# A change to a kernel

A Trainium2 kernel in raw Bass. Each change is traced through the code before it is run; then its result is given, and at the end why.

## The inputs

From the reference program:

~~~python
kernel_name = 'mk_flamingo_gated_d2_seqx_r8_30edf2'
~~~

The reference program's inputs, by name, type and shape:

~~~text
x: float32 [8, 256, 256]
ctx_1024: float32 [8, 64, 128]
g_xattn: float32 [2]
g_ffn: float32 [2]
L0_xattn_Wq: float32 [256, 2048]
L0_xattn_Wk: float32 [128, 2048]
L0_xattn_Wv: float32 [128, 2048]
L0_xattn_Wo: float32 [2048, 256]
L0_xattn_gq: float32 [128]
L0_xattn_gk: float32 [128]
L0_ffn_router_weight: float32 [64, 256]
L0_ffn_e_bias: float32 [64]
L0_ffn_w_gate: float32 [64, 256, 88]
L0_ffn_w_up: float32 [64, 256, 88]
L0_ffn_w_down: float32 [64, 88, 256]
L0_ffn_sh_gate: float32 [256, 88]
L0_ffn_sh_up: float32 [256, 88]
L0_ffn_sh_down: float32 [88, 256]
L1_xattn_Wq: float32 [256, 256]
L1_xattn_bq: float32 [256]
L1_xattn_Wk: float32 [128, 256]
L1_xattn_bk: float32 [256]
L1_xattn_Wv: float32 [128, 256]
L1_xattn_bv: float32 [256]
L1_xattn_Wkv_dca: float32 [128, 512]
L1_xattn_bkv_dca: float32 [512]
L1_xattn_qn_w: float32 [16]
L1_xattn_qn_b: float32 [16]
L1_xattn_kn_w: float32 [16]
L1_xattn_kn_b: float32 [16]
L1_xattn_kn_dca_w: float32 [16]
L1_xattn_kn_dca_b: float32 [16]
L1_xattn_Wo: float32 [256, 256]
L1_xattn_bo: float32 [256]
L1_ffn_gate_weight: float32 [8, 256]
L1_ffn_gate_up_weights: float32 [8, 352, 256]
L1_ffn_down_weights: float32 [8, 256, 176]
L1_ffn_shared_gate_up: float32 [704, 256]
L1_ffn_shared_down: float32 [256, 352]
~~~

## The kernel

This version passes the check below. Parts that the changes do not touch are left out, as marked.

~~~python
from contextlib import ExitStack
import concourse.bass as bass
from concourse import mybir
F32 = mybir.dt.float32
F32R = mybir.dt.float32r
I32 = mybir.dt.int32
ACT = mybir.ActivationFunctionType
ALU = mybir.AluOpType
AX = mybir.AxisListType
P = 128
B, SQ, DIM = 8, 256, 256
SKV, CDIM = 64, 128
T = B * SQ
NT = T // P
G = 4
NG = NT // G
C = DIM // P
H0, D0 = 16, 128
E0, I0, K0 = 64, 88, 8
CAP = 128
NA = 2
ROW = DIM + E0
# ... lines 23 to 32 left out
        self.banks, self.full, self.free = banks, full, free
    def end(self):
        return RingEnd(self)
class RingEnd:
    def __init__(self, ring):
        self.ring, self.base, self.even, self.k = ring, 0, 0, 0
    def at(self, before, each=0, i=0):
        assert each % 2 == 0
        self.base, self.even, self.k = before + each * i, before % 2, 0
    def _take(self):
        pos, bank = self.base + self.k, self.ring.banks[(self.even + self.k) % len(self.ring.banks)]
# ... lines 44 to 54 left out
    def evacuated(self, eng, back=1):
        eng.wait_ge(self.ring.free, self.base + self.k - back + 1)
    def skip(self, n):
        self.k += n
class Chain:
    def __init__(self, eng, sem):
        self.eng, self.sem, self.base, self.k = eng, sem, 0, 0
    def at(self, base):
        self.base, self.k = base, 0
    def add(self, ins):
        ins.then_inc(self.sem, 1)
        self.k += 1
        return self.k
    def wait(self, k=None):
        self.eng.wait_ge(self.sem, self.base + (self.k if k is None else k))
def flamingo(nc, a, out, stages=4):
    with ExitStack() as ctx:
        def sb(name, shape, dt=F32, scope=ctx):
            return scope.enter_context(nc.sbuf_tensor(name, shape, dt))
        def sem(name):
            return ctx.enter_context(nc.semaphore(name))
# ... lines 76 to 78 left out
        t_ring = Ring([bank[4], bank[5]], sem("t_full"), sem("t_free"))
# ... lines 80 to 101 left out
        rwT = sb("rwT", [P, C, E0])
        e_bias = sb("e_bias", [P, E0])
        sh_gu = sb("sh_gu", [P, C, 2 * I0])
        sh_dn = sb("sh_dn", [I0, DIM])
        before = sb("before", [P, 8, 8])
        key_base = sb("key_base", [P, NT])
        zeros = sb("zeros", [P, ROW])
        cand = sb("cand", [P, CAP])
        lists = sb("lists", [P, 2 * E0])
        taken = sb("taken", [P, E0])
        keep = sb("keep", [P, E0])
        late = sb("late", [P, E0])
        reversal = sb("reversal", [P, P])
        slotsT = sb("slotsT", [P, E0])
        spare = sb("spare", [P, E0])
        src_idx = sb("src_idx", [P, E0], I32)
        dst_idx = sb("dst_idx", [P, E0], I32)
# ... lines 119 to 149 left out
        xw = sb("xw", [P, 2, G, ROW], scope=rows)
        acc_rows = sb("acc_rows", [P, 2, NA, G, DIM], scope=rows)
        route_t = acc_rows[:].rearrange("p b n j d -> p (b n) (j d)")
        sigs = route_t[:, 3, 512:1024].rearrange("p (b n) -> p b n", b=2)
        keys2 = route_t[:, 2, 0:512].rearrange("p (j h e) -> p j h e", j=G, h=2)
        part = [route_t[:, n // 4, (n % 4) * 256:(n % 4 + 1) * 256] for n in range(16)]
        keyT = sb("keyT", [P, T // 2], scope=rows)
        rows.close()
        gu_hi = sb("gu_hi", [P, 2 * G * ROW + 2 * NA * G * DIM + T // 2 + 2 * DIM], F32R)[:, 0:C * 5 * 4 * F1].rearrange(
# ... lines 159 to 161 left out
        sh_h = sb("sh_h", [I0, NG, G * P], scope=second)
        w_gu = sb("w_gu", [P, 4, 2, C, 2 * I0], scope=second)
        w_dn = sb("w_dn", [I0, 4, 2, DIM], scope=second)
        xg = sb("xg", [P, 4, 2, ROW], scope=second)
# ... lines 166 to 216 left out
        table = nc.dram_tensor("table", (T + 1, ROW), F32, kind="Internal").ap()
        acc = [nc.dram_tensor(f"acc{n}", (T + CAP, DIM), F32, kind="Internal").ap() for n in range(NA)]
# ... lines 219 to 237 left out
        xnT_rounded = sem("xnT_rounded")
        xnT_ready = sem("xnT_ready")
        q_norm = sem("q_norm")
        n_copied = sem("n_copied")
        shifted = sem("shifted")
        exp_done = sem("exp_done")
        attn_ready = sem("attn_ready")
        o_full = sem("o_full")
        o_read = sem("o_read")
        stored = sem("stored")
        done1 = {e: sem(f"done1_{e}") for e in ("pe", "act", "dve", "pool")}
        r_loaded = sem("r_loaded")
        r_const = sem("r_const")
        zero_ready = sem("zero_ready")
        zeroed = sem("zeroed")
        table_stored = sem("table_stored")
        key_ready = sem("key_ready")
        rows_ready = sem("rows_ready")
        slot_chain = sem("slot_chain")
        slots_ready = sem("slots_ready")
        reversal_ready = sem("reversal_ready")
        list_step = sem("list_step")
        idx_ready = sem("idx_ready")
        idx_now = sem("idx_now")
        w_loaded = [sem(f"w_loaded{q}") for q in range(4)]
        xg_loaded = [sem(f"xg_loaded{q}") for q in range(4)]
        acc_added = [sem(f"acc_added{n}") for n in range(NA)]
        y_full = sem("y_full")
        y_ready = sem("y_ready")
        acc_loaded = [sem(f"acc_loaded{q}") for q in range(2)]
        acc_used = sem("acc_used")
        w3_loaded = sem("w3_loaded")
# ... lines 270 to 290 left out
        Q_PREP, Q_STEP = 4, 20
        S_PREP, S_STEP = 8, 16
        T_PREP, T_STEP = 8, 16
        T_HEADS = 8
        Q2, S2, T2 = Q_STEP * NG, S_PREP + S_STEP * NG, T_STEP * NG
        QR, SR, TR, TRF = 2, 2, 4, 3
        Q3, S3, T3 = Q2 + QR * NG, S2 + SR * NG, T2 + TR * NG + 3
        NQ = E0 // 8
# ... lines 299 to 306 left out
        def _(sp):
            sp.dma_start(x[:, 0:G, :], x_d[:, 0:G, :]).then_inc(x_loaded, 16)
            sp.dma_start(ctx_rows[:], ctx_d[0:P, :]).then_inc(ctx_loaded, 16)
            sp.dma_start(wk[:], a["L0_xattn_Wk"]).then_inc(wk_loaded, 16)
            wo_d = a["L0_xattn_Wo"].rearrange("(h p) n -> p h n", p=P)
            sp.dma_start(wvT[:], a["L0_xattn_WvT"]).then_inc(wv_loaded, 16)
            sp.dma_start(wo[:, 0:H0 // 2], wo_d[:, 0:H0 // 2]).then_inc(wo_loaded[0], 16)
            sp.dma_start(wq[:], a["L0_xattn_Wq"].rearrange("(c p) n -> p c n", p=P)).then_inc(wq_loaded, 16)
            sp.dma_start(wo[:, H0 // 2:H0], wo_d[:, H0 // 2:H0]).then_inc(wo_loaded[1], 16)
            sp.dma_start(x[:, G:NT, :], x_d[:, G:NT, :]).then_inc(x_rest_loaded, 16)
            for m in range(1, NG):
                sp.wait_ge(t_ring.full, 2 if m == 1 else T_PREP + 2 if m == 2 else
                           T_PREP + T_STEP * (m - 2) - T_HEADS + 2)
                sp.dma_start(ctx_rows[:], ctx_d[m * P:(m + 1) * P, :]).then_inc(ctx_loaded, 16)
            sp.wait_ge(zero_ready, 1)
            for n in range(NA):
                sp.dma_start(acc[n].rearrange("(p k) d -> p k d", p=P),
                             zeros[:, 0:DIM].unsqueeze(1).to_broadcast([P, (T + CAP) // P, DIM])).then_inc(zeroed, 16)
            sp.dma_start(table[T:T + 1, :], zeros[0:1, 0:ROW]).then_inc(table_stored, 16)
            table_d = table[0:T, :].rearrange("(n p) r -> p n r", p=P)
            with sp.Fori(0, NG) as i:
                sp.wait_ge(rows_ready, i + 1)
                sp.dma_start(table_d[:, bass.ds(G * i, G), :], xw[:, i % 2]).then_inc(table_stored, 16)
            def load_experts(i, q):
                sp.dma_start(w_gu[:, q], gu_d[:, bass.ds(8 * i + 2 * q, 2)]).then_inc(w_loaded[q], 16)
                sp.dma_start(w_dn[:, q], dn_d[:, bass.ds(8 * i + 2 * q, 2)]).then_inc(w_loaded[q], 16)
            gu_d = a["L0_ffn_w_gu"].rearrange("e (c p) n -> p e c n", p=P)
            dn_d = a["L0_ffn_w_down"].rearrange("e p n -> p e n")
            for e in done1.values():
                sp.wait_ge(e, 1)
            for q in range(4):
                load_experts(0, q)
            for dst, src in ((wq1[:], a["L1_xattn_Wq"].rearrange("(c p) n -> p c n", p=P)),
                             (wo1[:], a["L1_xattn_Wo"].rearrange("(c p) n -> p c n", p=P)),
                             (wkv1[:, 0, :], a["L1_kv_main"]), (wkv1[:, 1, :], a["L1_xattn_Wkv_dca"]),
                             (bq1[:], a["L1_xattn_bq"].partition_broadcast(P)),
                             (bo1[:], a["L1_xattn_bo"].unsqueeze(0)),
                             (norm_cols[:], a["L1_norm_cols"])):
                sp.dma_start(dst, src).then_inc(w3_loaded, 16)
            for b0 in (0, SKV):
                sp.dma_start(bkv1[b0:b0 + MAIN, :], a["L1_bkv_main"].partition_broadcast(MAIN)).then_inc(w3_loaded, 16)
                sp.dma_start(bkv1[b0 + MAIN:b0 + SKV, :], a["L1_xattn_bkv_dca"].partition_broadcast(
                    SKV - MAIN)).then_inc(w3_loaded, 16)
            sp.dma_start(ctx_rows[:], ctx_d[0:P, :]).then_inc(ctx_loaded, 16)
            with sp.Fori(1, NQ) as i:
                for q in range(4):
                    sp.wait_ge(y_full, 4 * i + q - 3)
                    load_experts(i, q)
            for n in range(NA):
                sp.wait_ge(acc_added[n], 16 * 4 * NQ)
            def load_sums(i):
                for n in range(NA):
                    sp.dma_start(acc_rows[:, i % 2, n], acc[n][i * G * P:(i + 1) * G * P, :].rearrange(
# ... lines 360 to 362 left out
            def next_context(i):
                sp.wait_ge(t_ring.full, T4 + 1 if i is first_group else T4 + TF + TA * (i - 1) + 1)
                sp.dma_start(ctx_rows[:], ctx_d[(i + 1) * P:(i + 2) * P, :] if i is first_group else
                             ctx_d[bass.ds((i + 1) * P, P), :]).then_inc(ctx_loaded, 16)
            first_group = 0
            for i in range(2, NG):
                sp.wait_ge(acc_used, NA * (i - 1))
                load_sums(i)
            next_context(0)
            sp.dma_start(gu1[:], a["L1_gu"].rearrange("(c p) e g n -> p c e g n", p=P)).then_inc(w4_loaded, 16)
            full = (FC - 1) * P
            sp.dma_start(dn1[:, 0:FC - 1, :], a["L1_down"][0:full, :].rearrange("(f p) n -> p f n", p=P)).then_inc(
                w4_loaded, 16)
            sp.dma_start(dn1[0:W1 - full, FC - 1, :], a["L1_down"][full:W1, :]).then_inc(w4_loaded, 16)
            sp.dma_start(gate1[:], a["L1_gateT"].rearrange("(c p) e -> p c e", p=P)).then_inc(w4_loaded, 16)
            with sp.Fori(1, NG - 1) as i:
                next_context(i)
            for i in range(NG):
                sp.wait_ge(o_read, 2 + 3 * NT + G * (i + 1))
                sp.dma_start(out_d[:, G * i:G * (i + 1), :], x[:, G * i:G * (i + 1), :]).then_inc(stored, 16)
            sp.wait_ge(stored, 16 * NG)
        @block.gpsimd
        def _(pool):
            pool.memset(ident[:], 0.0).then_inc(ident_zero, 1)
            pool.wait_ge(ident_zero, 1)
# ... lines 388 to 394 stand in the diff
            pool.wait_ge(ident_zero, 2)
            pool.affine_select(out=before[:], in_=before[:], compare_op=ALU.is_gt, fill=0.0,
                               base=0, pattern=[[1, 8], [-1, 8]], channel_multiplier=0).then_inc(r_const, 1)
            pool.affine_select(out=ident[:], in_=ident[:], compare_op=ALU.not_equal, fill=1.0,
                               base=0, pattern=[[-1, P]], channel_multiplier=1).then_inc(const_ready, 1)
            pool.wait_ge(reversal_ready, 1)
            pool.affine_select(out=reversal[:], in_=reversal[:], compare_op=ALU.not_equal, fill=1.0,
                               base=1 - P, pattern=[[1, P]], channel_multiplier=1).then_inc(reversal_ready, 1)
            def split_squares(i):
                for h in range(H0):
                    pool.wait_ge(q2_ready, H0 * i + h + 1)
                    pool.tensor_tensor(q2_lo[:, h % 3, :], q2[h % 2], q2_hi[:, h % 3, :],
                                       ALU.subtract).then_inc(q2_split, 1)
            with pool.Fori(0, NG) as i:
                split_squares(i)
            pool.drain().then_inc(done1["pool"], 1)
            def gather(i, q):
                pool.sem_inc(pool_wait_done, 1)
                for e in range(2):
                    pool.indirect_dma_start(xg[:, q, e, :], None, table, bass.IndirectOffsetOnAxis(
                        ap=src_now[:, q, e:e + 1], axis=0)).then_inc(xg_loaded[q], 16)
            def scatter(i, q):
                pool.wait_ge(y_ready, 4 * i + q + 1)
                for e in range(2):
                    if not (i is first_step and q == 0):
                        pool.wait_ge(acc_added[e], 16 * (4 * i + q))
                    pool.sem_inc(pool_wait_done, 1)
                    pool.indirect_dma_start(acc[e], bass.IndirectOffsetOnAxis(ap=dst_now[:, q, e:e + 1], axis=0),
                                            y[:, q, e, :], None, compute_op=ALU.add).then_inc(acc_added[e], 16)
            for e in ("pe", "act", "dve"):
                pool.wait_ge(done1[e], 1)
            pool.memset(head_mask[:], 1.0).then_inc(mask_step, 1)
            pool.wait_ge(mask_step, 1)
            pool.affine_select(out=head_mask[:], in_=head_mask[:], compare_op=ALU.is_ge, fill=0.0, base=0,
                               pattern=[[-D1, 8]], channel_multiplier=1).then_inc(mask_step, 1)
            pool.wait_ge(mask_step, 2)
            pool.affine_select(out=head_mask[:], in_=head_mask[:], compare_op=ALU.is_ge, fill=0.0, base=D1 - 1,
                               pattern=[[D1, 8]], channel_multiplier=-1).then_inc(mask_step, 1)
            pool.wait_ge(mask_step, 3)
            pool.memset(ctx1T[:], 0.0).then_inc(mask_step, 1)
            pool.wait_ge(table_stored, 16 * (NG + 1))
            pool.wait_ge(zeroed, 16 * NA)
            for q in range(3):
                pool.wait_ge(idx_now, q + 1)
                gather(0, q)
            def experts(i, last):
                for q in range(4):
                    if not (last and q):
                        pool.wait_ge(idx_now, 4 * i + q + 4)
                        gather(i, (q + 3) % 4)
                    scatter(i, q)
            first_step = 0
            experts(first_step, False)
            with pool.Fori(1, NQ - 1) as i:
                experts(i, False)
            experts(NQ - 1, True)
            first_group = 0
            def key_blocks(i):
                pool.wait_ge(t_ring.free, T4 + TA * i + (2 if i is first_group else 4))
                for b in range(2):
                    for c in range(C):
                        pool.tensor_tensor(
                            k_blocks[:, b, c], k1T[:, c, b * SKV:(b + 1) * SKV].unsqueeze(1).to_broadcast([P, 8, SKV]),
                            head_mask[:].unsqueeze(2).to_broadcast([P, 8, SKV]), ALU.mult).then_inc(k_blocks_ready, 1)
            key_blocks(0)
            with pool.Fori(1, NG - 1) as i:
# ... lines 461 to 463 left out
        def _(dve):
# ... lines 465 to 474 left out
            def inverse_root(y_, v, n):
# ... lines 476 to 478 left out
                ch.add(dve.tensor_scalar(y_.bitcast(I32), y_.bitcast(I32), -1.0, float(0x5F3759DF), ALU.mult,
                                         ALU.add))
                ch.wait()
                for _ in range(3):
                    ch.add(dve.tensor_tensor(t, y_, y_, ALU.mult))
                    ch.wait()
                    ch.add(dve.scalar_tensor_tensor(out=t, in0=t, scalar=-0.5, in1=v, op0=ALU.mult, op1=ALU.mult))
                    ch.wait()
                    ch.add(dve.scalar_tensor_tensor(out=y_, in0=t, scalar=1.5, in1=y_, op0=ALU.add, op1=ALU.mult))
                    ch.wait()
            ROOT_CHAIN = 11
            def over_head(v, n=D1):
                return v.unsqueeze(2).to_broadcast([P, v.shape[1], n])
# ... lines 492 to 504 left out
            def row_apply(i):
                for j in range(G):
                    dve.tensor_scalar(xn[:, j, :], x[:, G * i + j, :], mv[:, j, 0:1], rstd[:, j:j + 1],
                                      ALU.subtract, ALU.mult).then_inc(xn_ready, 1)
# ... lines 509 to 512 left out
            NORMED_CHAIN = 2 * G + 1 + ROOT_CHAIN
# ... lines 514 to 517 left out
            def key_norm(back):
                qr.evacuated(dve, back)
                ch.add(dve.tensor_tensor(ksq[:], ksb[:], ksb[:], ALU.mult))
# ... lines 521 to 523 left out
                ch.add(dve.tensor_scalar(kstat[:, 0, :], kstat[:, 0, :], 1.0 / D0, EPS0, ALU.mult, ALU.add))
                ch.wait()
                inverse_root(kstat[:, 1, :], kstat[:, 0, :], H0)
                dve.tensor_tensor(ksb[:], ksb[:], over_head(kstat[:, 1, :], D0), ALU.mult).then_inc(kn_ready, 1)
            def over(v):
                return v.unsqueeze(2).to_broadcast([P, H0, SKV])
            def residual(m, j, i=None, gate=0, one_bank=False):
                dve.wait_ge(o_full, G * m + j + 1)
                i = m if i is None else i
                xj = x[:, G * i + j, :]
                dve.scalar_tensor_tensor(out=xj, in0=o_banks[0 if one_bank else j % 2][:, 0:DIM],
                                         scalar=gates[:, gate:gate + 1], in1=xj, op0=ALU.mult,
                                         op1=ALU.add).then_inc(o_read, 1)
            KEY_CHAIN, ROOTS_CHAIN, SOFT_CHAIN = 3 + ROOT_CHAIN, 1 + ROOT_CHAIN, 4 * G
            PREP_CHAIN = 3 + NORMED_CHAIN + KEY_CHAIN
            STEP_CHAIN = NORMED_CHAIN + KEY_CHAIN + ROOTS_CHAIN + SOFT_CHAIN
            def softmax_pieces(i, par):
                def tile(j):
                    return raw[:, par, j, :].rearrange("p (h k) -> p h k", h=H0)
                def by_norm(j):
                    ch.add(dve.tensor_tensor(tile(j), tile(j), over(rq[:, j * H0:(j + 1) * H0]), ALU.mult))
# ... lines 545 to 558 left out
                def divide(j, before):
                    if before is not None:
                        dve.wait_ge(t_ring.full, before)
                    dve.tensor_tensor(prob.rearrange("p (h k) -> p h k", h=H0), tile(j),
                                      over(small[:, j, 1, 0:H0]), ALU.mult).then_inc(attn_ready, 1)
# ... lines 564 to 568 left out
            dve.scalar_tensor_tensor(out=gscale[:], in0=gqk[:, 0:1], scalar=float(D0) ** -0.5,
                                     in1=gqk[:, 1:2], op0=ALU.mult, op1=ALU.mult).then_inc(gqk_ready, 1)
# ... lines 571 to 580 left out
            def step(i, first_, last):
# ... lines 582 to 584 left out
                t0 = T_PREP + T_STEP * i - T_HEADS + (0 if last else 2)
# ... lines 586 to 593 left out
                for h in range(H0):
                    dve.tensor_copy(qT[:, h % 3, :], qr.read(dve)[:]).then_inc(q_ring.free, 1)
                    if not first_:
                        run = pieces.get(h, ())
                        for piece, j in zip(run[0::2], run[1::2]):
                            if piece is divide:
# ... lines 600 to 613 left out
                ch.add(dve.tensor_scalar(qvar[:], n_bank[:, 0:G * H0], 1.0 / D0, EPS0, ALU.mult, ALU.add))
# ... lines 615 to 618 left out
                ch.wait()
                inverse_root(rq[:], qvar[:], G * H0)
                assert first_ or last or ch.k == STEP_CHAIN, (ch.k, STEP_CHAIN)
            dve.wait_ge(gates_ready, 1)
            dve.wait_ge(x_rest_loaded, 16)
            step(0, True, False)
            with dve.Fori(1, NG - 1) as i:
                step(i, False, False)
            step(NG - 1, False, True)
            normed(0, EPS0)
            first_group = 0
            def shared_product(i):
                qr.at(Q2, QR, i)
# ... lines 632 to 638 stand in the diff
            by_norm, maximum, shift, sums, divide = softmax_pieces(NG - 1, (NG - 1) % 2)
            T_LAST = T2 - T_HEADS + TRF
            for j in range(G):
                by_norm(j)
                maximum(j)
                shift(j)
                if j:
                    sums(j - 1)
                    divide(j - 1, T_LAST + 2 * (j - 1) if j > 1 else None)
                if j > 1:
                    residual(NG - 1, j - 2, one_bank=True)
                if j == 2:
                    shared_product(0)
# ... lines 652 to 654 left out
            def tiles(v, n=E0):
                return v.rearrange("p (j e) -> p j e", j=G)
            def group_max(dst, v):
                return dve.tensor_reduce(dst, v.rearrange("p (g e) -> p g e", e=8), AX.X, ALU.max)
            def wide(v, n=8):
                return v.unsqueeze(2).to_broadcast([P, v.shape[1], n])
            def by8(v):
                return v.rearrange("p (g e) -> p g e", e=8)
            def rank_below(dst, v, count, t0, t1):
                a0 = v.unsqueeze(2).to_broadcast([P, G, 8, 8])
                a1 = v.unsqueeze(3).to_broadcast([P, G, 8, 8])
                r0, r1 = (t.rearrange("p (j g k) -> p j g k", j=G, g=8) for t in (t0, t1))
                ch.add(dve.tensor_tensor(r0, a0, a1, ALU.is_gt))
                ch.add(dve.tensor_tensor(r1, a0, a1, ALU.is_ge))
                ch.wait()
                ch.add(dve.tensor_tensor(r1, r1, before[:].unsqueeze(1).to_broadcast([P, G, 8, 8]), ALU.mult))
                ch.wait()
                ch.add(dve.tensor_tensor(t0, t0, t1, ALU.max))
                ch.wait()
                ch.add(dve.tensor_reduce(t1[:, 0:8 * G], by8(t0), AX.X, ALU.add))
                ch.wait()
                ch.add(dve.tensor_scalar(dst, t1[:, 0:8 * G], count - 0.5, None, ALU.is_lt))
                ch.wait()
# ... lines 678 to 693 stand in the diff
                top, sums = part[11][:, 0:32], part[11][:, 32:32 + G]
                ch.add(dve.tensor_tensor(tiles(sc), tiles(sig), e_bias[:].unsqueeze(1).to_broadcast([P, G, E0]),
                                         ALU.add))
                ch.wait()
                ch.add(group_max(m1, sc))
                ch.wait()
                ch.add(dve.tensor_tensor(by8(eq), by8(sc), wide(m1), ALU.is_equal))
                ch.wait()
                ch.add(dve.tensor_reduce(cnt, by8(eq), AX.X, ALU.add))
                ch.add(dve.scalar_tensor_tensor(out=oth, in0=eq, scalar=-FAR, in1=sc, op0=ALU.mult, op1=ALU.add))
                ch.wait()
                ch.add(group_max(m2, oth))
                ch.add(dve.tensor_scalar(dup, cnt, 1.5, 1.0, ALU.is_ge, ALU.subtract))
                ch.wait()
                ch.add(dve.scalar_tensor_tensor(out=dup, in0=dup, scalar=FAR, in1=m1, op0=ALU.mult, op1=ALU.add))
# ... lines 709 to 713 left out
                rank_below(gm, gs.rearrange("p (j g) -> p j g", j=G), 4, t0, t1)
                ch.add(dve.tensor_tensor(by8(msk), by8(sc), wide(gm), ALU.mult))
                ch.wait()
                dve.sem_inc(wait_done, 1)
                for j in range(G):
                    ch.add(dve.max(top[:, 8 * j:8 * j + 8], tiles(msk)[:, j, :]))
                ch.wait()
                dve.sem_inc(wait_done, 1)
                for j in range(G):
                    ch.add(dve.match_replace(tiles(rep)[:, j, :], top[:, 8 * j:8 * j + 8], tiles(msk)[:, j, :],
                                             -FAR))
                ch.wait()
# ... lines 726 to 741 stand in the diff
                ch.wait()
                dve.scalar_tensor_tensor(out=xw[:, i % 2, :, DIM:ROW], in0=tiles(t0), scalar=2.5,
                                         in1=sums.unsqueeze(2).to_broadcast([P, G, E0]), op0=ALU.mult,
                                         op1=ALU.mult).then_inc(rows_ready, 1)
# ... lines 746 to 762 stand in the diff
            dve.wait_ge(t_ring.free, T2 + TR * NG)
            def largest(dst, src):
                for r in range(CAP // 8):
                    sl.add(dve.max(dst[:, 8 * r:8 * r + 8], src))
                    sl.wait()
                    if r < CAP // 8 - 1:
                        sl.add(dve.match_replace(src, dst[:, 8 * r:8 * r + 8], src, 0.0))
                        sl.wait()
            largest(cand[:], keyT[:])
            dve.drain().then_inc(slots_ready, 1)
            lr = t_ring.end()
            lr.at(T2 + TR * NG)
            dve.tensor_copy(lists[:], lr.read(dve)[:, 0:2 * E0]).then_inc(t_ring.free, 1)
            lr.evacuated(dve)
            dve.tensor_scalar(taken[:], lists[:, 0:E0], 0.0, None, ALU.is_gt).then_inc(list_step, 1)
            dve.tensor_scalar(keep[:], lr.read(dve)[:, 0:E0], spare[:, 0:1], float(CAP), ALU.add,
                              ALU.is_lt).then_inc(t_ring.free, 1)
            lr.evacuated(dve)
            dve.tensor_tensor(late[:], lists[:, E0:2 * E0], keep[:], ALU.mult).then_inc(list_step, 1)
            dve.tensor_copy(slotsT[:], lr.read(dve)[:, 0:E0]).then_inc(t_ring.free, 1)
            dve.wait_ge(t_ring.free, T3)
            sl.add(dve.tensor_scalar(part[0][:, 0:E0], slotsT[:], -1.0, float(K0 * T), ALU.mult, ALU.add))
            sl.add(dve.tensor_scalar(part[1][:, 0:E0], slotsT[:], 0.0, None, ALU.is_equal))
            sl.wait()
            sl.add(dve.tensor_copy(src_idx[:], part[0][:, 0:E0]))
            sl.add(dve.tensor_tensor(part[1][:, 0:E0], part[1][:, 0:E0], spare[:], ALU.mult))
# ... lines 789 to 791 left out
            sl.add(dve.tensor_tensor(dst_idx[:], src_idx[:], part[1][:, 0:E0], ALU.add))
            sl.wait()
            def stage_source(i, q):
                dve.tensor_copy(src_now[:, q, :], src_idx[:, bass.ds(8 * i + 2 * q, 2)]).then_inc(idx_now, 1)
            for q in range(3):
                stage_source(0, q)
            def experts(i, last):
                qr.at(Q3, 4, i)
                for q in range(4):
# ... lines 801 to 804 left out
                    dve.tensor_tensor(act_h[:, q % 2, :], act_g[:, q % 2, :], b[0:I0, 0:2 * P],
                                      ALU.mult).then_inc(q_ring.free, 1)
                    if i is not first_step:
                        for n in range(NA):
                            dve.wait_ge(acc_added[n], 16 * (4 * i + q - 3))
                    dve.tensor_copy(dst_now[:, q, :], dst_idx[:, bass.ds(8 * i + 2 * q, 2)]).then_inc(idx_ready, 1)
                    dve.wait_ge(y_full, 4 * i + q + 1)
                    for e in range(2):
                        dve.tensor_scalar(y[:, q, e, :], o_banks[q % 2][:, e * DIM:(e + 1) * DIM],
                                          xg[:, q, e, bass.ds(DIM + 8 * i + 2 * q + e, 1)], None,
                                          ALU.mult).then_inc(y_ready if e else idx_ready, 1)
            first_step = 0
            experts(0, False)
            with dve.Fori(1, NQ - 1) as i:
                experts(i, False)
            def centre_weights():
# ... lines 821 to 827 left out
                for n, v in enumerate(heads_of):
                    dve.scalar_tensor_tensor(out=v, in0=over_head(w_mean[:, n, :]), scalar=-1.0 / D1, in1=v,
                                             op0=ALU.mult, op1=ALU.add).then_inc(w3_centred, 1)
# ... lines 831 to 846 left out
            def project_queries():
                for half in range(2):
                    dve.tensor_tensor(
                        qk1[:, 2 * half * H1:2 * (half + 1) * H1, :].rearrange("p (j h) d -> p j (h d)", j=2),
                        qr.read(dve)[:].rearrange("p (j n) -> p j n", j=2),
                        bq1[:].unsqueeze(1).to_broadcast([P, 2, DIM]), ALU.add).then_inc(q_ring.free, 1)
            def deviation(squared, lo=0, hi=QK):
# ... lines 854 to 857 left out
                ch.add(dve.tensor_scalar(v, v, 1.0 / D1, EPS1, ALU.mult, ALU.add))
                ch.wait()
                inverse_root(qk1_stat[:, 1, lo:hi], v, hi - lo)
            def scale(lo, hi, ready):
                v = qk1[:, lo:hi, :]
                dve.tensor_tensor(v, v, over_head(qk1_stat[:, 1, lo:hi]), ALU.mult).then_inc(ready, 1)
# ... lines 864 to 868 left out
            FRONT_CHAIN = NORMED_CHAIN + KEYS_CHAIN
# ... lines 870 to 880 left out
            def soft2_back(i, j):
# ... lines 882 to 887 left out
                for v, n, at in soft_spans(j):
                    dve.tensor_tensor(v, v, over_head(small[:, j, 1, at], n), ALU.mult).then_inc(attn_ready, 1)
            def attention_out(i, j):
                dve.wait_ge(o_full, G * (2 * NG + i) + j + 1)
                xj = x[:, G * i + j, :]
                dve.scalar_tensor_tensor(out=xj, in0=o_banks[j % 2][:, DIM:2 * DIM], scalar=gates[:, 1:2], in1=xj,
                                         op0=ALU.mult, op1=ALU.add).then_inc(o_read, 1)
# ... lines 895 to 907 left out
            def attention(i, norm, last):
                ch.at(ATT_BASE + FRONT_CHAIN + NORMED_CHAIN + ATT_CHAIN * i)
# ... lines 910 to 948 left out
            ATT_BASE = ROUTE_BASE + ROUTE_CHAIN * NG - NORMED_CHAIN + 1
# ... lines 950 to 955 left out
            def add_up(i):
                dve.wait_ge(acc_loaded[i % 2], 16 * NA * (i // 2 + 1))
                xi = x[:, G * i:G * (i + 1), :]
                for n in range(NA):
                    if n:
                        dve.wait_ge(acc_used, NA * i + n)
                    dve.scalar_tensor_tensor(out=xi, in0=acc_rows[:, i % 2, n], scalar=gates[:, 2:3],
                                             in1=xi, op0=ALU.mult, op1=ALU.add).then_inc(acc_used, 1)
# ... lines 964 to 974 left out
            dve.wait_ge(acc_used, NA)
# ... lines 976 to 980 left out
            dve.wait_ge(acc_used, 2 * NA)
# ... lines 982 to 984 left out
            dve.wait_ge(acc_used, NA * NG)
            assert ch.k == 1 + FRONT_CHAIN + NORMED_CHAIN + KEYS_CHAIN
            ATT_BASE += KEYS_CHAIN
            with dve.Fori(0, NG - 2) as i:
# ... lines 989 to 992 left out
            def gating(i):
                t0, t1 = rank_t[:, 0, :], rank_t[:, 1, :]
                lg, mx, sm = gate_s[:, 0, :], gate_s[:, 1, 0:G], gate_s[:, 2, 0:G]
                def wide_(v):
                    return v.unsqueeze(2).to_broadcast([P, G, E1])
# ... lines 998 to 1006 left out
                ch.add(dve.tensor_tensor(by8(lg), by8(lg), wide_(sm), ALU.mult))
                ch.wait()
                rank_below(gate_s[:, 1, :], by8(lg), 2, t0, t1)
                ch.add(dve.tensor_tensor(combine_w[:, :, 0:E1], by8(lg), by8(gate_s[:, 1, :]), ALU.mult))
# ... lines 1011 to 1023 left out
            def products(i, j, before=None):
                for p in range(5):
                    if before is not None and p in (2, 4):
# ... lines 1027 to 1029 left out
                    for e in range(2):
                        at = (2 * p + e) * F1
                        ins = dve.scalar_tensor_tensor(
                            out=act_v[:, j % 2, at:at + F1], in0=sg[:, (j + p) % 2, e * F1:(e + 1) * F1],
                            scalar=combine_w[:, j, 2 * p + e:2 * p + e + 1], in1=b[:, e * F1:(e + 1) * F1],
                            op0=ALU.mult, op1=ALU.mult)
                    ins.then_inc(q_ring.free, 1)
            tr = t_ring.end()
            def mixture(i, last):
# ... lines 1039 to 1042 left out
                if i is first_mixture:
# ... lines 1044 to 1063 left out
            MIX_BASE = ATT_BASE + ATT_CHAIN * NG + NORMED_CHAIN + 1 + GATE_CHAIN
            MIX_CHAIN = GATE_CHAIN + NORMED_CHAIN
# ... lines 1066 to 1072 left out
            with dve.Fori(1, NG - 1) as i:
# ... lines 1074 to 1076 left out
        def _(act):
# ... lines 1078 to 1080 left out
            act.dma_start(gqk[:, 0:1], a["L0_xattn_gq"].unsqueeze(1)).then_inc(gqk_loaded, 16)
            act.dma_start(gqk[:, 1:2], a["L0_xattn_gk"].unsqueeze(1)).then_inc(gqk_loaded, 16)
# ... lines 1083 to 1116 left out
            def fold_in(half):
                for p in range(4 * half, 4 * half + 4):
# ... lines 1119 to 1132 left out
            def step(i, first_, last):
                qr.at(Q_PREP, Q_STEP, i)
                sr.at(S_PREP, S_STEP, i)
                tr.at(T_PREP - (0 if first_ else T_HEADS), T_STEP, i)
# ... lines 1137 to 1153 left out
                        exponential(i - 1, exps[h], (i + 1) % 2)
                    if h >= 3 and h % 2:
                        scores_out((h - 3) // 2)
                scores_out(H0 // 2 - 1)
                values_in()
                if not last:
                    tokens_in()
                    keys_in()
            step(0, True, False)
            with act.Fori(1, NG - 1) as i:
                step(i, False, False)
            step(NG - 1, False, True)
            def route_front(i):
                sr.at(S2, SR, i)
                for c in range(C):
                    act.activation(xnT[:, c, :], tr.read(act)[:], ACT.Copy).then_inc(t_ring.free, 1)
                act.wait_ge(table_stored, 16 * i if i is not first_group else 16)
                act.activation(xw[:, i % 2, :, 0:DIM], xn[:], ACT.Copy)
                act.activation(sigs[:, i % 2, :], tr.read(act)[:, 0:G * E0], ACT.Sigmoid).then_inc(t_ring.free, 1)
                if i is not first_group:
                    act.wait_ge(q_ring.free, Q2 + QR * i)
                for half in range(2):
                    act.activation(sh_g[:, half * 2 * P:(half + 1) * 2 * P], sr.read(act)[0:I0, 0:2 * P],
                                   ACT.Silu).then_inc(s_ring.free, 1)
            first_group = 0
            exponential(NG - 1, 0, (NG - 1) % 2)
            tr.at(T2 - T_HEADS)
            route_front(first_group)
            for j in range(G):
                if j + 1 < G:
                    exponential(NG - 1, j + 1, (NG - 1) % 2)
                attn_out(j)
            act.drain().then_inc(done1["act"], 1)
            for e in done1.values():
                act.wait_ge(e, 1)
            def route(i, half, last):
                tr.at(T2 + TRF, TR, i)
                if not last:
                    route_front(i + 1)
                rows = slice(half * E0, (half + 1) * E0)
                act.activation(keyT[rows, bass.ds(G * P * (i - half * (NG // 2)), G * P)], tr.read(act)[rows, :],
                               ACT.Copy).then_inc(t_ring.free, 1)
            with act.Fori(0, NG // 2) as i:
                route(i, 0, False)
            with act.Fori(NG // 2, NG - 1) as i:
                route(i, 1, False)
            route(NG - 1, 1, True)
            def transposed(q):
                act.activation(xgT[:, q % 2], tr.read(act)[:].rearrange(
                    "p (e c t) -> p e c t", e=2, c=C), ACT.Copy).then_inc(t_ring.free, 1)
            def experts(i, last):
                tr.at(T3 + 1, 4, i)
                sr.at(S3, 4, i)
                for q in range(4):
                    act.activation(act_g[:, q % 2, :], sr.read(act)[0:I0, 0:2 * P],
                                   ACT.Silu).then_inc(s_ring.free, 1)
                    if not (last and q == 3):
                        transposed(q + 1)
            tr.at(T3)
            transposed(0)
            with act.Fori(0, NQ - 1) as i:
                experts(i, False)
# ... lines 1216 to 1248 left out
            def mixture_front():
# ... lines 1250 to 1254 left out
                for half in range(2):
                    act.activation(logits[:, half * 2 * E1:(half + 1) * 2 * E1], tr.read(act)[:, 0:2 * E1],
# ... lines 1257 to 1321 left out
            with act.Fori(0, NG - 1) as i:
                attention(i, False)
            attention(NG - 1, True)
            def mixture(i, last):
                sr.at(S5, SM, i)
                tr.at(T5 + TMF, TM, i)
                def silu(j, before=None):
                    for p in range(5):
                        if before is not None and p in (2, 4):
# ... lines 1331 to 1348 left out
                if i is first_mixture:
# ... lines 1350 to 1361 left out
            with act.Fori(1, NG - 1) as i:
# ... lines 1363 to 1365 left out
        def _(pe):
# ... lines 1367 to 1382 left out
            def fold(half):
                if half == 0:
                    pe.wait_ge(wv_loaded, 16)
                pe.wait_ge(wo_loaded[half], 16)
                for p in range(4 * half, 4 * half + 4):
# ... lines 1388 to 1431 left out
            def step(i, first_, last):
                qr.at(Q_PREP, Q_STEP, i)
                sr.at(S_PREP, S_STEP, i)
                tr.at(T_PREP - (0 if first_ else T_HEADS), T_STEP, i)
# ... lines 1436 to 1439 left out
                def scores(h, done):
# ... lines 1441 to 1443 left out
                    for half in range(2):
                        at, row = slice(half * 2 * P, (half + 1) * 2 * P), place[2 * half]
                        for n, v in enumerate((q2_hi, q2_lo)):
                            mm = pe.matmul(n_bank[0:H0, at], band_r[:, H0 - 1 - row:2 * H0 - 1 - row],
                                           v[:, h % 3, at], start=(h == half == n == 0),
                                           stop=(h == H0 - 1 and half == n == 1))
# ... lines 1450 to 1496 left out
            def route_front(i):
# ... lines 1498 to 1501 left out
                for j in range(G):
                    for c in range(C):
                        mm = pe.matmul(b[:, j * E0:(j + 1) * E0], xnT[:, c, j * P:(j + 1) * P], rwT[:, c, :],
                                       start=(c == 0), stop=(c == C - 1))
                mm.then_inc(t_ring.full, 1)
                for half in range(2):
                    for ring, end, o in ((s_ring, sr, 0), (q_ring, qr, I0)):
                        b = end.fill(pe)
                        for c in range(C):
                            mm = pe.matmul(b[0:I0, 0:2 * P], sh_gu[:, c, o:o + I0],
                                           xnT[:, c, half * 2 * P:(half + 1) * 2 * P], start=(c == 0),
                                           stop=(c == C - 1))
                        mm.then_inc(ring.full, 1)
            pe.wait_ge(r_loaded, 64)
            tr.at(T2 - T_HEADS)
            route_front(0)
            for j in range(G):
                transpose_attn(NG - 1, j)
                output(NG - 1, j)
            pe.drain().then_inc(done1["pe"], 1)
            def route(i, last):
# ... lines 1523 to 1529 stand in the diff
                    mm = pe.transpose(b[:, j * P:(j + 1) * P], keys2[:, j].rearrange("p h e -> p (h e)"), ident[:])
                mm.then_inc(t_ring.full, 1)
            first_group = 0
            route(first_group, False)
            with pe.Fori(1, NG - 1) as i:
                route(i, False)
            route(NG - 1, True)
            tr.at(T2 + TR * NG)
            pe.wait_ge(slots_ready, 1)
            pe.transpose(tr.fill(pe)[:, 0:P], cand[:], ident[:]).then_inc(t_ring.full, 1)
            pe.wait_ge(list_step, 1)
            pe.matmul(tr.fill(pe)[:, 0:E0], ones[:], taken[:], start=True, stop=True).then_inc(t_ring.full, 1)
            pe.wait_ge(list_step, 2)
            pe.wait_ge(reversal_ready, 2)
            b = tr.fill(pe)[:, 0:E0]
            pe.matmul(b, ident[:], lists[:, 0:E0], start=True, stop=False)
# ... lines 1546 to 1554 left out
            def experts(i, last):
# ... lines 1556 to 1558 left out
                for q in range(4):
# ... lines 1560 to 1571 left out
                    if q < 2:
                        pe.wait_ge(y_ready if i is not first_step else o_read,
                                   4 * i + q - 1 if i is not first_step else 2 + NT)
# ... lines 1575 to 1584 left out
            with pe.Fori(1, NQ - 1) as i:
                experts(i, False)
            experts(NQ - 1, True)
            first_group = 0
            def front(i):
                pe.wait_ge(ctx_loaded, 16 * (NG + i + 1))
                pe.transpose(tr.fill(pe)[:, 0:P], ctx_rows[:], ident[:]).then_inc(t_ring.full, 1)
                if i is not first_group:
# ... lines 1593 to 1596 left out
            def projections(i):
                if i is not first_group:
# ... lines 1599 to 1606 left out
            def project_queries():
                for half in range(2):
                    b = qr.fill(pe)
                    for k in range(2):
                        j = 2 * half + k
# ... lines 1612 to 1640 left out
            def mixture_front(i):
                transpose_xn(3 * NG + i)
                for half in range(2):
                    b = tr.fill(pe)
                    for k in range(2):
                        j = 2 * half + k
# ... lines 1647 to 1710 left out
            for i in range(NG):
                for j in range(G):
                    pe.wait_ge(o_read, G * (NG + i) + j + 1)
                    pe.matmul(o_banks[j % 2][:, 0:DIM], sh_h[:, i, j * P:(j + 1) * P], sh_dn[:], start=True,
# ... lines 1715 to 1724 left out
            def mixture(i, last):
# ... lines 1726 to 1728 left out
                def gates_ups(j, before=None):
                    for p in range(5):
                        if before is not None and p in (2, 4):
# ... lines 1732 to 1764 left out
                if i is first_mixture:
# ... lines 1766 to 1779 left out
            with pe.Fori(1, NG - 1) as i:
# ... lines 1781 to 1786 left out
def kernel(**inputs):
# ... lines 1788 to 1794 left out
    laid_out["L0_ffn_router_weightT"] = np.asarray(inputs["L0_ffn_router_weight"]).T
# ... lines 1796 to 1802 left out
    laid_out["L1_down"] = np.concatenate([down, np.asarray(inputs["L1_ffn_shared_down"]).T], axis=0)
# ... lines 1804 to 1808 left out
    laid_out["L1_gateT"] = np.asarray(inputs["L1_ffn_gate_weight"]).T
# ... lines 1810 to 1817 left out
~~~

## The check

Each version is built for the chip and then run in the instruction-level simulator with its race detector on. The run must end, and the outputs must be finite and agree with the reference within bounds. A version can fail by a data race, a semaphore race, a deadlock, NaN or inf, wrong values, a read of memory that it has not written, or a refusal by the build. The simulator fills memory that was never written with NaN and refuses most reads of bytes that still belong to an earlier tile.

## Change 1, to the kernel above

~~~diff
--- before.py
+++ after.py
@@ -388,7 +388,7 @@
             pool.memset(zeros[:], 0.0).then_inc(zero_ready, 1)
             pool.memset(reversal[:], 0.0).then_inc(reversal_ready, 1)
             pool.memset(before[:], 1.0).then_inc(ident_zero, 1)
-            pool.iota(key_base[:], pattern=[[-K0 * P * G, NG], [K0 - K0 * P, G]], base=K0 * T + 1,
+            pool.iota(key_base[:], pattern=[[-K0 * P * G, NG], [K0 - K0 * P, G]], base=K0 * T,
                       channel_multiplier=-K0, allow_small_or_imprecise_dtypes=True).then_inc(r_const, 1)
             pool.iota(spare[:], pattern=[[0, E0]], base=0, channel_multiplier=1,
                       allow_small_or_imprecise_dtypes=True).then_inc(r_const, 1)
@@ -632,7 +632,7 @@
                 for half in range(2):
                     dve.wait_ge(s_ring.free, S2 + SR * i + half + 1)
                     h = slice(half * 2 * P, (half + 1) * 2 * P)
-                    at = sh_h[:, i, h] if i is first_group else sh_h[:, bass.ds(i, 1), h].rearrange("p o t -> p (o t)")
+                    at = sh_h[:, i, h]
                     dve.tensor_tensor(at, sh_g[:, h], qr.read(dve)[0:I0, 0:2 * P],
                                       ALU.mult).then_inc(q_ring.free, 1)
             dve.wait_ge(s_ring.free, S_PREP + S_STEP * (NG - 1) + 8)
@@ -678,16 +678,17 @@
             dve.wait_ge(r_const, 3)
             dve.wait_ge(r_loaded, 64)
             dve.wait_ge(zeroed, 16 * NA)
-            ROUTE_CHAIN = NORMED_CHAIN + 24 + 2 * G
+            ROUTE_CHAIN = NORMED_CHAIN + 22 + 2 * G
             ROUTE_BASE = PREP_CHAIN + STEP_CHAIN * NG - KEY_CHAIN
             def route(i, last):
                 ch.at(ROUTE_BASE + ROUTE_CHAIN * i)
-                dve.wait_ge(t_ring.free, T2 - T_HEADS + TRF if i is first_group else T2 + TRF + TR * i)
+                dve.wait_ge(t_ring.free, T2 - T_HEADS + TRF if i is first_group else T2 + TRF + TR * i - 1)
                 if not last:
                     normed(i + 1, EPS0)
+                if i is not first_group:
+                    shared_product(i)
                 if i is first_group:
                     residual(NG - 1, G - 2, one_bank=True)
-                dve.wait_ge(table_stored, 16 * (i + 1))
                 sig, sc, eq, oth, msk, rep, t0, t1, sel = [sigs[:, i % 2, :]] + part[1:8] + part[0:1]
                 m = part[10]
                 m1, cnt, m2, dup, gs, gm = (m[:, 32 * n:32 * n + 32] for n in range(6))
@@ -726,16 +727,15 @@
                 ch.add(dve.tensor_tensor(sel, rep, msk, ALU.not_equal))
                 ch.wait()
                 ch.add(dve.tensor_tensor(t0, sel, sig, ALU.mult))
-                ch.add(dve.tensor_tensor_scan(t1, sel, none[:], 0.0, ALU.add, ALU.add))
                 ch.wait()
                 ch.add(dve.tensor_reduce(sums, tiles(t0), AX.X, ALU.add))
-                ch.add(dve.scalar_tensor_tensor(
-                    out=tiles(t1), in0=tiles(t1), scalar=-1.0,
-                    in1=key_base[:, bass.ds(G * i, G)].unsqueeze(2).to_broadcast([P, G, E0]),
-                    op0=ALU.mult, op1=ALU.add))
-                ch.wait()
-                for half in range(2):
-                    dve.tensor_tensor(keys2[:, :, half, :], tiles(t1), tiles(sel), ALU.mult).then_inc(key_ready, 1)
+                if i is not first_group:
+                    dve.wait_ge(t_ring.free, T2 + TRF + TR * i)
+                dve.tensor_tensor(keys2[:, :, i // (NG // 2), :], tiles(sel), key_base[:, G * i:G * (i + 1)].unsqueeze(
+                    2).to_broadcast([P, G, E0]), ALU.mult).then_inc(key_ready, 1)
+                ch.wait()
+                if i > 1:
+                    dve.wait_ge(table_stored, 16 * i)
                 ch.add(dve.tensor_scalar(sums, sums, 1e-20, None, ALU.add))
                 ch.wait()
                 ch.add(dve.reciprocal(sums, sums))
@@ -746,17 +746,14 @@
                 if i is first_group:
                     residual(NG - 1, G - 1, one_bank=True)
                     dve.wait_ge(o_read, 2 + NT)
-                if not last:
-                    shared_product(i + 1)
                 assert last or ch.k == ROUTE_CHAIN
             ch.at(ROUTE_BASE)
-            none = part[12]
-            ch.add(dve.memset(none, 0.0))
+            ch.add(dve.memset(keys2, 0.0))
             ch.wait()
             ROUTE_BASE += 1
             first_group = 0
             route(first_group, False)
-            with dve.Fori(1, NG - 1) as i:
+            for i in range(1, NG - 1):
                 route(i, False)
             route(NG - 1, True)
             sl = Chain(dve, slot_chain)
@@ -1523,7 +1520,7 @@
                 tr.at(T2 + TRF, TR, i)
                 if not last:
                     route_front(i + 1)
-                pe.wait_ge(key_ready, 2 * (i + 1))
+                pe.wait_ge(key_ready, i + 1)
                 b = tr.fill(pe)
                 pe.sem_inc(pe_wait_done, 1)
                 for j in range(G):
~~~

### Trace

1. The diff in order.
- `key_base`: iota base falls from `K0 * T + 1` to `K0 * T`; the pattern stays `[[-K0 * P * G, NG], [K0 - K0 * P, G]]`.
- `shared_product`: `sh_h[:, i, h]` with a Python integer.
- Route head: `ROUTE_CHAIN` 24 becomes 22; the first `t_ring.free` wait drops by one for i > 0; `shared_product(i)` moves in; the `table_stored` wait of `16 * (i + 1)` goes.
- Key part: the scan and the subtract go; a single product writes one half of `keys2`; a later `t_ring.free` wait and a `table_stored` wait of `16 * i` for i > 1 come in.
- Tail: `shared_product(i + 1)` goes; `none` goes; `keys2` is zeroed; the Fori becomes a Python loop.
- PE: `key_ready` wait is `i + 1`.

2. `key_base`, with K0 = 8, P = 128, G = 4, T = 2048. Before the change, column (i, j) of partition p held 16385 - 4096i - 1016j - 8p. The scan `tensor_tensor_scan(t1, sel, none[:], 0.0, ...)` ran over all 256 columns of `part`, so it counted across the four tiles. With eight experts per token, the count at the r-th chosen expert of tile j was 8j + r. The key was therefore 16385 - 4096i - 1016j - 8p - 8j - r = 16384 - 8(512i + 128j + p) - (r - 1). The +8 per j in the iota step cancelled the 8j of the scan, and the +1 cancelled r starting at 1.

3. Does the new key still name the token? It is `sel * key_base`, that is 16384 - 4096i - 1016j - 8p = 16384 - 8(token - j). The base lost its +1, but the step kept its +8 per tile although the scan that cancelled it is gone.
- Token 0 (j = 0, p = 0): 16384, offset 0, correct.
- Token 128 (j = 1, p = 0): 15368, offset 1016 = 8 * 127, so it names token 127.
- Token 256 (j = 2, p = 0): offset 2032 = 8 * 254.
- Middle trip i = 2, j = 3, p = 10, token 1418: offset 8192 + 3048 + 80 = 11320 = 8 * 1415.
- Last token 2047 (i = 3, j = 3, p = 127): offset 12288 + 3048 + 1016 = 16352 = 8 * 2044.

4. Can a later line mend it? `sl.add(dve.tensor_scalar(part[0][:, 0:E0], slotsT[:], -1.0, float(K0 * T), ALU.mult, ALU.add))` recovers 8(token - j). Lines 789 to 791 are left out, but they are unchanged, and with the old keys they had to turn 8 * token + (r - 1) into the token. Given 1016, the value that formerly meant token 127 with r = 1, they give 127. `src_idx` and `dst_idx` thus name token - j in three of every four tiles. The gather takes the wrong row of `table`, its weight column belongs to the wrong token and may be 0 for that expert, and the scatter adds to the wrong row of `acc`.

5. Tiles also meet at the seams: tokens 127 and 128 share key 15368. If both chose one expert, its destination list names row 127 twice. The Trainium skill's DMA page says that a repeated index in an accumulating scatter keeps exactly one addend. On the chip this adds to the same wrong result and stays finite.

6. `keys2` halves. `i // (NG // 2)` is 0, 0, 1, 1. PE transposes both halves, and ACT copies `rows = slice(half * E0, (half + 1) * E0)` with half 0 for i = 0, 1 and half 1 for i = 2, 3. The unused half is 0 from the memset or stale from i = 1, and neither is copied. `memset(keys2, 0.0)` is chain-waited before the first route and covers part[8] and part[9] only. No NaN arises.

7. Does the write of `keys2` overtake PE's read? Ring counts: T2 = 64, T2 + TRF = 67. The wait `T2 + TRF + TR * i` is 71 for i = 1, met only after ACT copied group 0's transpose. For i = 3 it is 79, after group 2's. One `key_ready` per trip meets `i + 1`. Ordered.

8. The lowered first wait is 70 for i = 1: front(1) frees 67, 68, 69, and the third free is the Sigmoid, so `sigs` is complete. The unsignalled copy of `xn` into `xw` precedes that Sigmoid on ACT, a strict FIFO queue, so `normed(2)` may follow as far as that read goes.

9. Could moving `shared_product` deadlock? Trip 1 waits on the Silu of front(1), which waits `q_ring.free` at Q2 + 2; that comes from `shared_product(0)` before the routes. Front(2)'s Silu waits Q2 + 4, given by `shared_product(1)` in trip 1, before the wait for 71. ACT reaches keyT(0) after front(1) only, so 71 is reachable. Trip 3 runs the same with `shared_product(3)`. No cycle.

10. Chain count: the scan and the subtract were the two removed `ch.add` calls, so 24 becomes 22. The added memset replaces the old memset, matching `ROUTE_BASE += 1`.

11. `table_stored`: the zero row gives 16, group 0 gives 32, group 1 gives 48. The old route 1 waited for 32 before `rows_ready` 2, so group 1's store could not start before group 0's had landed. Is that still so? Route 1 now has no such wait, and its wait for 71 leads back only to front(1), which asks for 16. Group 1's store may thus be issued while group 0's is in flight, and the waits for 32 in ACT's front(2) and in route 2 could be met partly by group 1. The Trainium skill warns of two DMAs in flight on one semaphore. A store of about 1.4 KiB times 4 rows per partition is short beside a whole routing trip, so actual confusion is unlikely, yet no printed line orders it. This stays a real but schedule-dependent weakness.

12. Weighing. Step 3 is certain on every schedule: the `K0` in the iota step has lost the scan it compensated, so three quarters of the tokens are routed under an index one to three too small. The values stay finite and in range (0 to 2044, or T and above for empty slots). Step 11 might be reported as a semaphore race first, if the detector treats the two stores on one queue as unordered; it ranks second as schedule-dependent. The forecast is wrong values.

Verdict before the run: it gives wrong values (chance of passing: 3 in 100).

### Result

The version failed with a semaphore race.

~~~text
SemaphoreRace: SP (I-92) increments semaphore 148:table_stored from 32 to 48 and is not ordered after Activation (I-10394)'s wait for it >= 32, which can be met by SP (I-92) (incremented it to 32) and also by this update: on hardware the wait may pass after either.
~~~

## Trying a fix

Step 11 found this race: group 1's store makes 32 to 48 beside front(2)'s `table_stored` wait for 32. Group 2's passes front(3)'s 48 alike. DVE must wait `16 * (i + 1)` before each `rows_ready`. Step 3's leftover `K0` in the iota step is mended too.

~~~diff
--- before.py
+++ after.py
@@ -389,5 +389,5 @@
             pool.memset(reversal[:], 0.0).then_inc(reversal_ready, 1)
             pool.memset(before[:], 1.0).then_inc(ident_zero, 1)
-            pool.iota(key_base[:], pattern=[[-K0 * P * G, NG], [K0 - K0 * P, G]], base=K0 * T,
+            pool.iota(key_base[:], pattern=[[-K0 * P * G, NG], [-K0 * P, G]], base=K0 * T,
                       channel_multiplier=-K0, allow_small_or_imprecise_dtypes=True).then_inc(r_const, 1)
             pool.iota(spare[:], pattern=[[0, E0]], base=0, channel_multiplier=1,
@@ -735,6 +735,5 @@
                     2).to_broadcast([P, G, E0]), ALU.mult).then_inc(key_ready, 1)
                 ch.wait()
-                if i > 1:
-                    dve.wait_ge(table_stored, 16 * i)
+                dve.wait_ge(table_stored, 16 * (i + 1))
                 ch.add(dve.tensor_scalar(sums, sums, 1e-20, None, ALU.add))
                 ch.wait()
~~~

Each group's store now follows the landing of the previous one, so every later increment is ordered after those an ACT wait counted. Trip i needs only the store released by trip i - 1, so no cycle arises. Keys become 16384 - 8 * token, distinct and positive. The left-out lines 789 to 791 likely still divide by eight. The main risk is another fault in the unrolled route that the first race hid. Chance of passing: 88 in 100.

The patched version passed the check.

The pass bears out the missing order; the patched version was not run on a chip. The patch cures the fault and keeps neighbouring stores apart, as the kernel before change 1 did. "DVE must wait" is too strong: SP could wait before each store. "Before each `rows_ready`" is too strong as well, since only trips 1 and 2 need the wait. Trip 0 follows ACT's wait for 16 in front(0), which counts the zero row. Trip 3 passes the ring wait for 79 only after ACT's wait for 48 in front(3), and Pool's wait for `16 * (NG + 1)` asks for the total. "Trip i needs only the store released by trip i - 1" fails for trip 0, which needs the zero row. The iota edit was not tested alone, and its divide by eight is a guess at lines 789 to 791.

## Why change 1 failed

Among DMA stores on one semaphore, an increment that a wait did not count is safe only when it is ordered after that wait or after the increments counted. The message applies this rule, and the Trainium skill's DMA page gives the reason: two in-flight DMAs can fill each other's count. Before the change, DVE's wait for `16 * (i + 1)` protected the stores. A chip could be harmed, with ACT overwriting rows that group 0's store still reads (not run).

The trace in hindsight. Step 12 ranked the race "second as schedule-dependent". That assumed the detector needs an actual collision, or might treat stores on one queue as ordered. The skill says DMAs on one queue are unordered in completion. Step 11 had already shown that no printed line orders the pair, so a detector that goes by ordering could report the race without a collision, and during the run, before outputs are compared.

Step 11's "unlikely" rested on guessed timing, and its size is wrong: `ROW` is 320 floats, 1280 bytes or 1.25 KiB, not 1.4 KiB.

Steps 2 to 4 named a second fault, the stale `K0` in `[K0 - K0 * P, G]`. The arithmetic of the keys holds. The patched version does not have it; it uses `[-K0 * P, G]`. No run had the race mended and the old step kept, so the wrong values themselves were not shown.

To carry over. When a wait on a DMA semaphore is removed or delayed, check whether it kept two stores on that semaphore from being in flight together. If nothing else does, look at each wait that asks for less than their total. Where an increment that it did not count is ordered neither after that wait nor after the increments that it counted, forecast the semaphore race ahead of wrong values, however unlikely the overlap seems. The two `zeroed` stores in the patched version share a semaphore in flight without harm, because the printed waits ask for the total, `16 * NA`.
